# A change to a kernel

A Trainium2 kernel in raw Bass. Each change is traced through the code before it is run; then its result is given, and at the end why.

## The inputs

The reference program's inputs, by name, type and shape:

~~~text
L0_attn_x: float32 [2, 4096, 256]
L0_attn_W_in: float32 [256, 1288]
L0_attn_conv_w: float32 [768, 4]
L0_attn_conv_b: float32 [768]
L0_attn_dt_bias: float32 [8]
L0_attn_A_log: float32 [8]
L0_attn_D_skip: float32 [8]
L0_attn_rms_w: float32 [512]
L0_attn_W_out: float32 [512, 256]
L0_attn_glu_w: float32 [256, 512]
L0_attn_glu_b: float32 [512]
L0_attn_ln_w: float32 [256]
L0_attn_ln_b: float32 [256]
L0_ffn_input_ids: int32 [2, 128]
L0_ffn_gate_w: float32 [16, 256]
L0_ffn_gate_b: float32 [16]
L0_ffn_w13: float32 [16, 256, 256]
L0_ffn_w2: float32 [16, 256, 128]
L0_ffn_w13_s: float32 [256, 256]
L0_ffn_w2_s: float32 [256, 128]
L0_c: float32 [2, 256]
L0_wmod: float32 [256, 1536]
~~~

## The kernel

This version passes the check below. Parts that the changes do not touch are left out, as marked.

~~~python
from contextlib import ExitStack
import numpy as np
import concourse.bass as bass
from concourse import mybir
ALU = mybir.AluOpType
ACT = mybir.ActivationFunctionType
F32 = mybir.dt.float32
F32R = mybir.dt.float32r
P = 128
NB = 2
SEQ = 4096
D = 256
# ... lines 13 to 23 left out
NE = 16
# ... lines 25 to 28 left out
CH = GROUP // P
STEPS = SEQ // GROUP
MGROUP = 512
MT = MGROUP // P
# ... lines 33 to 38 left out
EW = KD * 2 * INTER + D
CAP = SEQ * NB + P
ROWS = NE * CAP + NE * P
TILES = NB * SEQ // P
BLOCKS = NB * SEQ * TOPK // P + NE
PAIRS = BLOCKS // 2
MAGIC = 12582912.0
KEPT = 13
RW = D + 2
U32 = mybir.dt.uint32
I32 = mybir.dt.int32
def build(nc, t, x2_dram, h_dram, h2_dram, par_dram, cs_dram, xs_dram, ys_dram, out):
    ctx = ExitStack()
    def sb(name, shape, dt=F32):
        return ctx.enter_context(nc.sbuf_tensor(name, shape, dt))
    taken = []
    def sem(name):
        taken.append(nc.alloc_semaphore(name=name))
        return taken[-1]
# ... lines 58 to 60 left out
            def _(sp):
                for semaphore, per_step in counts[0::3]:
                    sp.sem_inc(semaphore, per_step)
            @block.vector
            def _(dve):
                for semaphore, per_step in counts[1::3]:
                    dve.sem_inc(semaphore, per_step)
            @block.gpsimd
            def _(pool):
                for semaphore, per_step in counts[2::3]:
                    pool.sem_inc(semaphore, per_step)
# ... lines 72 to 76 left out
    with ctx:
        bank = [ctx.enter_context(nc.psum_tensor(f"bank{n}", [P, 512], F32)) for n in range(8)]
        mod = [sb(f"mod{b}", [P, 4, KD]) for b in range(NB)]
        gate_b_row = [sb(f"gb_row{b}", [P, D]) for b in range(NB)]
        ident = sb("ident", [P, P])
        minus_half = sb("minus_half", [P, MT])
        gate_ln = sb("gate_ln", [P, NB, 2, D])
        run = sb("run", [P, NE])
        sparse = ExitStack()
        expert_tiles = []
        def tables():
            expert_tiles.extend([sb("shared_hi", [P, EW], F32R), sb("shared_lo", [P, EW], F32R),
                                 sb("x2_kept", [P, KEPT * MT, D])])
            expert_tiles.extend(sparse.enter_context(nc.sbuf_tensor(name, shape, dt)) for name, shape, dt in (
                ("wh", [P, NE, EW], F32R), ("wl", [P, NE, EW], F32R), ("rows_at", [1, PAIRS, 2], I32),
                ("weights_at", [1, PAIRS, 2], I32)))
            return expert_tiles
# ... lines 94 to 96 left out
        sh, sl, x2, wh, wl, rows_at, weights_at = expert_tiles
# ... lines 98 to 104 left out
def stand_alone(eng, counter):
    eng.sem_inc(counter, 1)
def prepare_tokens(nc, sem, t, mod, gate_b_row, gate_ln, ident, minus_half, bank, win, wout, wglu, after, far, convw,
# ... lines 108 to 110 left out
    ALL = CHUNKS * H
    XBUF = 4
    with ExitStack() as ctx:
        def sb(name, shape, dt=F32):
            return ctx.enter_context(nc.sbuf_tensor(name, shape, dt))
        def two(name, shape, dt=F32):
# ... lines 117 to 124 left out
        raw = [sb(f"raw_w{n}", [P, cols]) for n, cols in enumerate((IN_COLS, IN_COLS, KI * D, KD * 2 * D))]
# ... lines 126 to 135 left out
        st = two("pst", [P, MT, 6])
# ... lines 137 to 142 left out
        sums = sb("sums", [P, PIECES, ALL // P, P], F32R)
# ... lines 144 to 149 left out
            sem("p_" + n) for n in ("cond_in", "wmod_in", "ident_in", "lnw_in", "silu_done", "wide_done", "cols_ps",
                                    "gates_ps", "mod_done", "half_done"))
# ... lines 152 to 154 left out
        hi_done = sem("pw_hi")
# ... lines 156 to 165 left out
        stored = [sem(f"p_stored{n}") for n in range(2)]
        link = sem("p_link")
# ... lines 168 to 184 left out
        consts = [(w_dt, "W_dt"), (rms, "rms_w"), (upto, "upto"), (after_raw, "after"), (far_raw, "far"), (convw, "conv_w"),
                  (convb, "conv_b"), (dtb, "dt_bias"), (negA, "A_log"), (dcol, "D_col"), (glub, "glu_b")] + route_consts
        CONSTS = 16 * len(consts)
        ones = route_consts[0][0]
# ... lines 189 to 191 left out
        with nc.Block() as block:
# ... lines 193 to 199 left out
                def store(n):
                    sp.wait_ge(hT_done, KD * (n + 1))
                    sp.dma_start(rows(h_dram[0], n).rearrange("s p k t -> p k s t"),
                                 hT[n % 2][:, :, :].rearrange("p k (s t) -> p k s t", t=GROUP)
                                 ).then_inc(stored[n % 2], 16)
# ... lines 205 to 345 left out
                def then_wait(ins):
                    links[0] += 1
                    ins.then_inc(link, 1)
                    dve.wait_ge(link, links[0])
# ... lines 350 to 461 left out
            def _(pool):
                pool.wait_ge(half_done, 1)
                for n in range(GROUPS):
                    pool.wait_ge(eps_done, n + 1)
                    pool.tensor_tensor(rs[n % 2][:, :], rs[n % 2][:, :], minus_half[:, :], ALU.pow
                                       ).then_inc(root_done, 1)
def mixer(nc, sem, prime, clear_semaphores, tables, t, mod, gate_b_row, gate_ln, ident, minus_half, bank, run, h_dram, h2_dram, par_dram,
          cs_dram, x2_dram, xs_dram):
    with ExitStack() as ctx:
        inner = ctx.enter_context(ExitStack())
        def sb(name, shape, dt=F32):
            return inner.enter_context(nc.sbuf_tensor(name, shape, dt))
        def both(name, shape, dt=F32):
            return [sb(f"{name}{b}", shape, dt) for b in range(NB)]
        def kept(name, shape, dt=F32):
            return ctx.enter_context(nc.sbuf_tensor(name, shape, dt, side="right"))
        def both_kept(name, shape, dt=F32):
            return [kept(f"{name}{b}", shape, dt) for b in range(NB)]
        counts = []
# ... lines 481 to 485 left out
        win = [sb(f"win_{h}", [P, KD, IN_COLS], F32R) for h in ("hi", "lo")]
        wout = [sb(f"wout_{h}", [P, KI, D], F32R) for h in ("hi", "lo")]
        wglu = [sb(f"wglu_{h}", [P, KD, 2 * D], F32R) for h in ("hi", "lo")]
        after = sb("after", [P, P], F32R)
# ... lines 490 to 494 left out
        ones = kept("ones", [P, P])
# ... lines 496 to 500 left out
        prepare_tokens(nc, sem, t, mod, gate_b_row, gate_ln, ident, minus_half, bank, win, wout, wglu, after, far,
                       convw, convb, skip_w, glub,
                       [(ones, "ones"), (earlier, "earlier"), (gatew, "gate_w"), (gateb, "gate_b"), (slot0, "slot0"),
                        (tail_of, "tail_of")], h_dram, par_dram, cs_dram)
# ... lines 505 to 511 stand in the diff
        hTh = both("hTh", [P, KD, GROUP], F32R)
        hTl = both("hTl", [P, KD, GROUP], F32R)
        zs = both("zs", [P, CH, DI])
        xc = both("xc", [P, MC, TAPS - 1 + GROUP])
# ... lines 516 to 533 left out
        h2 = [[kept(f"h2_{b}{p}", [P, KD, GROUP]) for p in range(2)] for b in range(NB)]
# ... lines 535 to 544 left out
        val = kept("val", [P, MT, NE])
# ... lines 546 to 549 left out
        with nc.Block() as block:
            @block.sync
            def _(sp):
                sp.dma_start(dec[0][0:EROWS, 0, :, :], t["minus_head"]).then_inc(set_in, 16)
            @block.scalar
            def _(act):
                act.wait_ge(set_in, 16)
                for c in range(CH):
                    act.activation(ends_i[c][:, :, :], dec[0][0:EROWS, 0, :, :], ACT.Copy)
            @block.gpsimd
            def _(pool):
                for b in range(NB):
                    pool.memset(state[b][:, :], 0.0)
                    pool.memset(xc[b][:, :, GROUP:GROUP + TAPS - 1], 0.0)
                pool.memset(best[:, :, :], 3.0e38)
                pool.memset(run[:, :], 0.0)
# ... lines 566 to 591 left out
        st_done = sems("st_done", CH)
# ... lines 593 to 607 left out
        tanh_done = sems("tanh_done", 1)
        ag_done = sems("ag_done", 1)
        y2_done = sems("y2_done", 1)
        y2T_ps = sems("y2T_ps", 1)
# ... lines 612 to 616 left out
        stored = sems("x2_stored", 16)
# ... lines 618 to 622 left out
        h2_done = sems("h2_done", 1)
        h2_stored = sems("h2_stored", 16)
# ... lines 625 to 627 left out
        rows_done = sems("rows_done", 1)
# ... lines 629 to 640 left out
        prime(counts)
        held_dve = sem("held_dve")
        held_pool = sem("held_pool")
# ... lines 644 to 650 stand in the diff
            return not isinstance(value, int) or value > 0
        def up_to(value, top):
            return min(value, top) if isinstance(value, int) else value
        def turn_x2(pe, b, g, p):
            pe.wait_ge(xn_done[b], g + 1)
            pe.wait_ge(yTl_done[1 - b], up_to(CH * (g + b) + 1, CH * (STEPS + 1)))
            pe.wait_ge(tanh2_done[b], g)
            xn = sg[b][:, :, :].rearrange("p k t -> p (k t)")
            for k in range(KD):
                for c in range(CH):
                    last = pe.transpose(Q(1 - b, 0)[:, k * GROUP + c * P:k * GROUP + (c + 1) * P],
                                        xn[:, c * D + k * P:c * D + (k + 1) * P], ident[:, :])
            last.then_inc(xT2_ps[b], 1)
        def logits(pe, b, g, p):
            pe.wait_ge(h2_done[b], g + 1)
            for c in range(CH):
                for k in range(KD):
                    last = pe.matmul(Q(1 - b, 0)[:, c * NE:(c + 1) * NE], h2[b][p][:, k, c * P:(c + 1) * P],
                                     gatew[:, k, :], start=(k == 0), stop=(k == KD - 1))
            last.then_inc(logit_ps[b], 1)
        def turn_rows(pe, b, g, p):
            pe.wait_ge(h2_done[b], g + 1)
            pe.wait_ge(st_done[b], up_to(CH * (g + 3), CH * (STEPS + 1)))
            pe.wait_ge(rows_done[b], g)
            if b == 1:
                pe.wait_ge(pos_read, g + 1)
            for c in range(CH):
                for k in range(KD):
# ... lines 679 to 690 stand in the diff
                pe.matmul(POS[:, (c + 1) * NE:MT * NE].rearrange("p (c e) -> p c e", e=NE), ones[:, :],
                          mask[:, c, :].unsqueeze(1).to_broadcast([P, MT - 1 - c, NE]),
                          start=False, stop=False, skip_group_check=True)
            pe.matmul(POS[:, 0:MT * NE].rearrange("p (c e) -> p c e", e=NE), ones[:, :],
                      run[:, :].unsqueeze(1).to_broadcast([P, MT, NE]),
                      start=False, stop=True, skip_group_check=True).then_inc(pos_ps, 1)
        def normalize(act, b, g, p):
            act.wait_ge(nmr_done[b], g + 1)
            xn = sg[b][:, :, :].rearrange("p k t -> p (k t)")
            for c in range(CH):
                last = act.activation(xn[:, c * D:(c + 1) * D], xr[b][:, c, :], ACT.Identity,
                                      bias=nmr[b][:, c:c + 1], scale=rs[b][:, c:c + 1])
            last.then_inc(xn_done[b], 1)
        def modulate(act, b, g, p):
            act.wait_ge(xT2_ps[b], g + 1)
            act.wait_ge(h2_stored[b], 16 * g)
            if above_zero(g - 1):
                act.wait_ge(rows_ps[b], g - 1)
            for k in range(KD):
                last = act.activation(h2[b][p][:, k, :], Q(1 - b, 0)[:, k * GROUP:(k + 1) * GROUP], ACT.Identity,
                                      bias=mod[b][:, 3, k:k + 1], scale=mod[b][:, 2, k:k + 1])
            last.then_inc(h2_done[b], 1)
        def score_tanh(act, b, g, p):
            act.wait_ge(logit_ps[b], g + 1)
            if above_zero(g - 1):
                act.wait_ge(placed_done, g - 1)
            act.activation(score[p][:, CH * b:CH * (b + 1), :].rearrange("p c e -> p (c e)"),
                           Q(1 - b, 0)[:, 0:CH * NE], ACT.Tanh, scale=0.5).then_inc(tanh2_done[b], 1)
        def copy_rows(act, b, g, p):
            act.wait_ge(rows_ps[b], g + 1)
            act.wait_ge(placed_done, g + 1)
            if g > 1:
                act.wait_ge(scattered[b], SENT * (g - 1))
            for k in range(TOPK):
                act.activation(rows[b][:, :, k, 0:D], Q(b, 3)[:, :].rearrange("p (c d) -> p c d", c=CH), ACT.Copy)
            act.activation(rows[b][:, :, :, D:RW], tail_of[:, CH * b:CH * (b + 1), :, :], ACT.Copy
                           ).then_inc(rows_done[b], 1)
        def shift_of_norm3(dve, b, g, p):
            dve.wait_ge(root3[b], g + 1)
            dve.scalar_tensor_tensor(nmr[b][:, :], mv[b][:, :, 0], -1.0, rs[b][:, :], ALU.mult, ALU.mult
                                     ).then_inc(nmr_done[b], 1)
        def choose(dve, g, p):
            n = [0]
            def then_wait(ins):
                n[0] += 1
                ins.then_inc(chosen_link, 1)
                dve.wait_ge(chosen_link, CHOSEN * g + n[0])
# ... lines 738 to 756 left out
            then_wait(dve.tensor_reduce(wsum[:, :], wsel[:, :, :], mybir.AxisListType.X, ALU.add))
            then_wait(dve.reciprocal(wsum[:, :], wsum[:, :]))
            then_wait(dve.scalar_tensor_tensor(wsel[:, :, :], wsel[:, :, :], ROUTE_SCALE,
                                               wsum[:, :].unsqueeze(2).to_broadcast([P, MT, NE]),
# ... lines 761 to 767 stand in the diff
            def then_wait(ins):
                n[0] += 1
                ins.then_inc(placed_link, 1)
                dve.wait_ge(placed_link, PLACED * g + n[0])
            dve.wait_ge(pos_read, g + 1)
            then_wait(dve.tensor_tensor(val[:, :, :], val[:, :, :], mask[:, :, :], ALU.mult))
# ... lines 774 to 795 left out
        def scatter(pool, b, g, p, part):
            if part.start == 0:
                pool.wait_ge(rows_done[b], g + 1)
# ... lines 799 to 805 left out
        def halves(eng, half):
            def step(i, p, chosen, sent, last=False):
                half((1, i), (0, i), (1, i - 1), soon=None if last else (0, i + 1), routed=(0, i - 1, 1 - p), chosen=(i - 2, p) if chosen else None,
                     copied=(1, i - 3, 1 - p) if sent else None, sent=(0, i - 3, 1 - p) if sent else None)
# ... lines 810 to 816 stand in the diff
            half((0, 2), (1, 1), (0, 1), soon=(1, 2))
            step(2, 0, False, False)
            step(3, 1, True, False)
            for i in range(4, STEPS):
# ... lines 821 to 827 stand in the diff
                sp.dma_start(xs_dram[NE * CAP:ROWS, :], t["pads"][NE * P:2 * NE * P, :]).then_inc(spare, 16)
                def step(dram, b, i):
                    return dram[b, bass.ds(i - 1, 1)].rearrange("o p c d -> p (o c) d")
                def load_h(b, i):
# ... lines 832 to 835 left out
                    sp.dma_start(hT[b][i % 2][:, :, :], step(h_dram[0], b, i)).then_inc(hT_in[b], 16)
# ... lines 837 to 844 left out
                def load_ends(b, i, c):
                    sp.wait_ge(dec_ps[1 - b], CH * (i - 1 + b) + c + 1)
                    ends = cs_dram[b, bass.ds(i - 1, 1), c].rearrange("o p h i -> (o p) h i")
# ... lines 848 to 851 left out
                def load_again(b, i):
                    sp.wait_ge(stored[b], 16 * i)
                    sp.wait_ge(xn_done[b], i)
                    sp.dma_start(xr[b][:, :, :], step(t["x"], b, i)).then_inc(xr_in[b], 16)
                def store(b, i):
                    sp.wait_ge(xo_done[b], i + 1)
                    sp.dma_start(step(x2_dram, b, i), xr[b][:, :, :]).then_inc(stored[b], 16)
# ... lines 859 to 865 stand in the diff
                        load_again(*second)
                    if first:
                        load_par(*first)
                        for c in range(CH):
# ... lines 870 to 878 stand in the diff
                def project_xbc(b, i, pair):
# ... lines 880 to 887 left out
                    if pair == 2:
                        pe.wait_ge(tanh_done[b], i)
# ... lines 890 to 998 left out
                def transpose_y2(b, i):
                    pe.wait_ge(y2_done[b], i + 1)
                    pe.wait_ge(tanh_done[b], i + 1)
                    for c in range(CH):
                        for k in range(KD):
# ... lines 1004 to 1016 stand in the diff
                        x_by_token(*second, 0)
# ... lines 1018 to 1025 stand in the diff
                        glu(*tail)
                    if second:
                        exponents(*second, 1)
                    if first:
                        project_xbc(*first, 0)
                    if second:
                        b_by_token(*second)
                    if tail:
# ... lines 1034 to 1039 stand in the diff
                        within(*second, 0)
                        from_state(*second, 1)
# ... lines 1042 to 1049 left out
                    if first:
                        project_z(*first, 0)
# ... lines 1052 to 1057 stand in the diff
                    act.wait_ge(hT_in[b], 16 * (i + 1))
                    act.wait_ge(z_ps[b], CH * i)
                    act.activation(hTh[b][:, :, :], hT[b][i % 2][:, :, :], ACT.Copy).then_inc(hTh_done[b], 1)
# ... lines 1061 to 1117 left out
                def split_y1(b, i):
                    act.wait_ge(y1_done[b], i + 1)
                    act.wait_ge(glu_ps[1 - b], i + b)
                    act.activation(y1h[:, :, :], y1[b][:, :, :], ACT.Copy).then_inc(y1h_done[b], 1)
                def halve_and_tanh(b, i):
# ... lines 1123 to 1127 left out
                                       bias=glub[:, m:m + 1], scale=0.5)
                    for m in range(KD):
# ... lines 1130 to 1136 stand in the diff
                    if routed:
                        normalize(act, *routed)
# ... lines 1139 to 1142 left out
                    if routed:
                        modulate(act, *routed)
                    if second:
                        silu_xbc(*second, 2)
# ... lines 1147 to 1156 stand in the diff
                        copy_b(*second)
                    if first:
                        copy_xbc(*first, 0)
# ... lines 1160 to 1178 left out
                    if first:
                        start_conv(*first, 2)
# ... lines 1181 to 1186 stand in the diff
                    n = MC * (TAPS - 1) * i
                    if pair == 0:
# ... lines 1189 to 1191 left out
                    for tap in range(TAPS - 1):
                        for m in (2 * pair, 2 * pair + 1):
                            if tap > 0:
                                dve.wait_ge(tap_done[b], n + (pair * (TAPS - 1) + tap - 1) * 2 + m % 2 + 1)
                            dve.scalar_tensor_tensor(cv[b][:, m, :], xc[b][:, m, tap:tap + GROUP],
                                                     convw[:, m, tap:tap + 1], cv[b][:, m, :],
                                                     ALU.mult, ALU.add).then_inc(tap_done[b], 1)
# ... lines 1199 to 1290 left out
                def norm3_aggr(b, i):
                    dve.wait_ge(ln3[b], 3 * i + 1)
                    stand_alone(dve, held_dve)
                    for c in range(CH):
                        last = dve.bn_aggr(mv[b][:, c, :], st[b][:, c, :])
# ... lines 1296 to 1302 stand in the diff
                        add_h(*tail)
                    if second:
# ... lines 1305 to 1307 left out
                    if second:
                        for c in range(CH):
                            times_dt(*second, c)
# ... lines 1311 to 1316 stand in the diff
                        gated(*tail)
                    if tail:
# ... lines 1319 to 1341 left out
                        norm3_aggr(*tail)
                    if first:
# ... lines 1344 to 1350 stand in the diff
                    pool.wait_ge(ln2[b], 3 * i + 3)
                    root(pool, rs[b][:, :], CH).then_inc(root2[b], 1)
# ... lines 1353 to 1355 left out
                def split_h(b, i):
                    pool.wait_ge(hTh_done[b], i + 1)
                    pool.wait_ge(z_ps[b], CH * i)
                    pool.tensor_tensor(hTl[b][:, :, :], hT[b][i % 2][:, :, :], hTh[b][:, :, :].bitcast(F32),
                                       ALU.subtract).then_inc(hTl_done[b], 1)
# ... lines 1361 to 1370 left out
                def split_y1(b, i):
                    pool.wait_ge(y1h_done[b], i + 1)
                    pool.wait_ge(y1_done[b], i + 1)
                    pool.tensor_tensor(y1l[:, :, :], y1[b][:, :, :], y1h[:, :, :].bitcast(F32),
                                       ALU.subtract).then_inc(y1l_done[b], 1)
                def shift_x(b, i):
                    pool.wait_ge(xr_in[b], 16 * (i + 1))
                    pool.tensor_tensor(xr[b][:, :, :], xr[b][:, :, :],
                                       gate_ln[:, b, 1, :].unsqueeze(1).to_broadcast([P, CH, D]),
                                       ALU.add).then_inc(xb_done[b], 1)
# ... lines 1381 to 1387 stand in the diff
                        root_norm3(pool, *routed)
                    if sent:
                        scatter(pool, *sent, slice(0, 2))
# ... lines 1391 to 1393 left out
                    if soon:
                        split_h(*soon)
                    if tail:
# ... lines 1397 to 1404 stand in the diff
                        root_norm2(*tail)
# ... lines 1406 to 1409 left out
                        root_y(*second, 1)
# ... lines 1411 to 1556 stand in the diff
                for b in range(NB):
                    pool.wait_ge(scattered[b], SENT * STEPS)
# ... lines 1559 to 1567 left out
def blocks(nc, sem, ident, bank, wh, wl, rows_at, weights_at, xs_dram, ys_dram, x2, x2_dram):
# ... lines 1569 to 1571 left out
    REASON = "the tables hold rows of the block list and offsets of the 16 experts, built from counts"
    with ExitStack() as ctx:
        def several(n, name, shape, dt=F32):
            return [ctx.enter_context(nc.sbuf_tensor(f"{name}{b}", shape, dt)) for b in range(n)]
# ... lines 1576 to 1597 left out
        with nc.Block() as block:
            @block.sync
            def _(sp):
                def row_of(u):
                    _, at = nc.values_load_multi_w_load_instructions(
                        rows_at[0:1, u, :], [mybir.EngineType.SP],
                        min_val=0, max_val=ROWS - P, skip_runtime_bounds_check_because=REASON)
# ... lines 1605 to 1621 left out
            def _(pe):
# ... lines 1623 to 1629 left out
                def up(u, n):
# ... lines 1631 to 1635 left out
                    for k in range(KD):
                        cols = bass.ds(at[u][n] + k * 2 * INTER, 2 * INTER)
# ... lines 1638 to 1649 left out
                def down(u):
# ... lines 1651 to 1654 left out
                    for n in range(2):
                        cols = bass.ds(at[u][n] + KD * 2 * INTER, D)
# ... lines 1657 to 1659 left out
                def bases(u):
                    _, offsets = nc.values_load_multi_w_load_instructions(
# ... lines 1662 to 1778 left out
def combine(nc, sem, gate_b_row, ident, bank, sh, sl, kept, h2_dram, x2_dram, ys_dram, out):
# ... lines 1780 to 1783 left out
    with ExitStack() as ctx:
        def several(n, name, shape, dt=F32):
            return [ctx.enter_context(nc.sbuf_tensor(f"{name}{b}", shape, dt)) for b in range(n)]
# ... lines 1787 to 1826 left out
                def store(g):
                    b, j = divmod(g, MSTEPS)
                    sp.wait_ge(o_done, 2 * (g + 1))
                    sp.dma_start(out[b, j * MGROUP:(j + 1) * MGROUP, :].rearrange("(c p) d -> p c d", p=P),
                                 x2[g]).then_inc(o_out, 16)
# ... lines 1832 to 1963 left out
    pads = np.zeros((2 * NE * P, RW), np.float32)
# ... lines 1965 to 2023 left out
    h2_dram = nc.dram_tensor("h2_dram", (NB, STEPS, P, KD, GROUP), F32, kind="Internal").ap()
    xs_dram = nc.dram_tensor("xs_dram", (ROWS, RW), F32, kind="Internal").ap()
# ... lines 2026 to 2029 left out
~~~

## The check

Each version is built for the chip and then run in the instruction-level simulator with its race detector on. The run must end, and the outputs must be finite and agree with the reference within bounds. A version can fail by a data race, a semaphore race, a deadlock, NaN or inf, wrong values, a read of memory that it has not written, or a refusal by the build. The simulator fills memory that was never written with NaN and refuses most reads of bytes that still belong to an earlier tile.

## Change 1, to the kernel above

~~~diff
--- before.py
+++ after.py
@@ -505,7 +505,7 @@
         clear_semaphores()
         par = both("par", [P, PARS, CH, H])
         xr = both_kept("xr", [P, CH, D])
-        st = both("st", [P, CH, 6])
+        st = both_kept("st", [P, CH, 6])
         mv = both_kept("mv", [P, CH, 2])
         rs = both_kept("rs", [P, CH])
         hT = [[sb(f"hT_{b}{p}", [P, KD, GROUP]) for p in range(2)] for b in range(NB)]
@@ -644,7 +644,26 @@
         scattered = [sem(f"scattered{b}") for b in range(NB)]
         spare = sem("spare")
         SENT = 16 * CH * TOPK
-        EARLY = 5
+        inner.close()
+        sh, sl, kept_x2, wh, wl, rows_at, weights_at = tables()
+        RAW = 11
+        EARLY = 4
+        early_raws_in = sem("p_early_raws_in")
+        N = STEPS
+        small = {name: sb("p_" + name, shape, dt) for name, shape, dt in (
+            ("first", [P, 3], F32), ("pad0", [P, NE], F32), ("padded", [P, NE], F32), ("sums0", [P, NE], F32),
+            ("sums1", [P, NE], F32), ("under", [P, 3, NE], F32), ("below", [P, 3, NE], F32), ("expert", [P, 3], F32),
+            ("past", [P, 3], F32), ("cols", [P, 2, 3], F32), ("pad_at", [1, NE], I32))}
+        first, pad0, padded, sums0, sums1, under, below, expert, past, cols, pad_at = small.values()
+        sums = (sums0, sums1)
+        room = kept_x2[:, :, :].rearrange("p n d -> p (n d)")
+        raw = [room[:, r * EW:(r + 1) * EW] for r in range(RAW)]
+        pads = room[:, RAW * EW:RAW * EW + NE * RW].rearrange("p (e r) -> p e r", r=RW)
+        first_raws_in, last_raws_in, pads_in = sem("p_first_raws_in"), sem("p_last_raws_in"), sem("p_pads_in")
+        hi_done, lo_done, consts, run_done, count_ps, pad_done, cols_done, rows_ready, link, padding = (
+            sem("p_" + n) for n in ("hi_done", "lo_done", "consts", "run_done", "count_ps", "pad_done", "cols_done",
+                                    "rows_ready", "link2", "padding"))
+        REASON = "the table holds the first free row of each expert, built from counts"
         def Q(b, n):
             return bank[4 * b + n]
         def above_zero(value):
@@ -679,12 +698,17 @@
                     last = pe.transpose(Q(b, 3)[:, c * D + k * P:c * D + (k + 1) * P],
                                         h2[b][p][:, k, c * P:(c + 1) * P], ident[:, :])
             last.then_inc(rows_ps[b], 1)
+        def place_bank(g):
+            return Q(0, 2) if g >= STEPS - 1 else Q(1, 3)
         def positions(pe, g, p):
             pe.wait_ge(mask_set, g + 1)
             pe.wait_ge(placed_done, g)
-            pe.wait_ge(rows_done[1], g)
-            pe.wait_ge(st_done[1], up_to(CH * (g + 2), CH * (STEPS + 1)))
-            POS = Q(1, 3)
+            if g >= STEPS - 1:
+                pe.wait_ge(tanh_done[0], STEPS + 1)
+            else:
+                pe.wait_ge(rows_done[1], g)
+                pe.wait_ge(st_done[1], up_to(CH * (g + 2), CH * (STEPS + 1)))
+            POS = place_bank(g)
             pe.matmul(POS[:, 0:MT * NE], earlier[:, :], mask[:, :, :].rearrange("p c e -> p (c e)"),
                       start=True, stop=False, skip_group_check=True)
             for c in range(MT - 1):
@@ -761,7 +785,7 @@
                                                ALU.mult, ALU.mult))
         def read_positions(dve, g, p):
             dve.wait_ge(pos_ps, g + 1)
-            dve.tensor_tensor(val[:, :, :], Q(1, 3)[:, 0:MT * NE].rearrange("p (c e) -> p c e", e=NE),
+            dve.tensor_tensor(val[:, :, :], place_bank(g)[:, 0:MT * NE].rearrange("p (c e) -> p c e", e=NE),
                               slot0[:, :, :], ALU.add).then_inc(pos_read, 1)
         def assign(dve, g, p):
             n = [0]
@@ -810,7 +834,8 @@
                 half(None if last else (0, i + 1), (1, i), (0, i), soon=None if last else (1, i + 1),
                      routed=(1, i - 1, 1 - p),
                      placed=(i - 2, p) if chosen else None, copied=(0, i - 2, p) if chosen else None,
-                     sent=(1, i - 3, 1 - p) if sent else None, late=(0, i - 2, p) if last else None)
+                     sent=(1, i - 3, 1 - p) if sent else None, late=(0, i - 2, p) if last else None,
+                     picked=(i - 1, 1 - p) if last else None)
             half(None, None, None, soon=(0, 1))
             half((0, 1), None, None, soon=(1, 1))
             half((1, 1), (0, 1), None, soon=(0, 2))
@@ -821,7 +846,7 @@
                 step(i, i % 2, True, True)
             n = STEPS
             step(n, 0, True, True, True)
-            half(None, None, (1, n), routed=(0, n, 0), chosen=(n - 1, 1), early=(1, n - 2, 0))
+            half(None, None, (1, n), routed=(0, n, 0), located=(n - 1, 1))
         with nc.Block() as block:
             @block.sync
             def _(sp):
@@ -859,7 +884,7 @@
                 def store_h2(b, g, p):
                     sp.wait_ge(h2_done[b], g + 1)
                     sp.dma_start(step(h2_dram, b, g), h2[b][p][:, :, :]).then_inc(h2_stored[b], 16)
-                def half(first, second, tail, soon=None, routed=None, chosen=None, placed=None, copied=None, sent=None, early=None, late=None):
+                def half(first, second, tail, soon=None, routed=None, chosen=None, placed=None, copied=None, sent=None, late=None, picked=None, located=None):
                     if soon:
                         load_h(*soon)
                     if second:
@@ -870,9 +895,42 @@
                             load_ends(*first, c)
                     if routed:
                         store_h2(*routed)
-                    if tail:
+                    if tail and not located:
                         store(*tail)
                 halves(sp, half)
+                def load_raw(r):
+                    if r < EARLY:
+                        sp.dma_start(raw[r], t["experts"][r]).then_inc(early_raws_in, 16)
+                    elif r < RAW:
+                        sp.dma_start(raw[r], t["experts"][r]).then_inc(first_raws_in, 16)
+                    else:
+                        sp.wait_ge(lo_done, r - RAW + 1)
+                        sp.dma_start(raw[r % RAW], t["experts"][r]).then_inc(last_raws_in, 16)
+                for r in range(EARLY):
+                    load_raw(r)
+                sp.wait_ge(y2T_ps[1], N + 1)
+                for tile, name in ((first, "block_first"), (pad0, "pad0")):
+                    sp.dma_start(tile[:, :], t[name]).then_inc(consts, 16)
+                for r in range(EARLY, RAW):
+                    load_raw(r)
+                sp.dma_start(pads[:, :, :], t["pads"][0:NE * P, :].rearrange("(e p) r -> p e r", p=P)).then_inc(pads_in, 16)
+                store(1, N)
+                sp.wait_ge(h2_done[1], N + 1)
+                sp.dma_start(h2_dram[1, N - 1:N].rearrange("o p c d -> p (o c) d"), h2[1][0][:, :, :]
+                             ).then_inc(h2_stored[1], 16)
+                for r in range(RAW, NE + 1):
+                    load_raw(r)
+                sp.wait_ge(pads_in, 16)
+                sp.wait_ge(pad_done, 1)
+                _, pad_rows = nc.values_load_multi_w_load_instructions(
+                    pad_at[0:1, :], [mybir.EngineType.SP],
+                    min_val=0, max_val=NE * CAP - P, skip_runtime_bounds_check_because=REASON)
+                for e in range(NE):
+                    sp.dma_start(xs_dram[bass.ds(pad_rows[e], P), :], pads[:, e, :]).then_inc(padding, 16)
+                for b in range(NB):
+                    sp.wait_ge(stored[b], 16 * (N + 1))
+                    sp.wait_ge(h2_stored[b], 16 * (N + 1))
+                sp.wait_ge(padding, 16 * NE)
                 sp.wait_ge(spare, 16)
             @block.tensor
             def _(pe):
@@ -1004,13 +1062,15 @@
                             last = pe.transpose(Q(b, 1)[:, c * D + k * P:c * D + (k + 1) * P],
                                                 y1[b][:, k, c * P:(c + 1) * P], ident[:, :])
                     last.then_inc(y2T_ps[b], 1)
-                def half(first, second, tail, soon=None, routed=None, chosen=None, placed=None, copied=None, sent=None, early=None, late=None):
+                def half(first, second, tail, soon=None, routed=None, chosen=None, placed=None, copied=None, sent=None, late=None, picked=None, located=None):
                     if second:
                         project_z(*second, 1)
                     if tail:
                         project_out(*tail)
                     if second:
                         exponents(*second, 0)
+                    if located:
+                        positions(pe, *located)
                     if routed:
                         turn_x2(pe, *routed)
                     if second:
@@ -1018,8 +1078,8 @@
                         x_by_token(*second, 1)
                     if tail:
                         state_add(*tail, 1)
-                    if early:
-                        turn_rows(pe, *early)
+                    if located:
+                        turn_rows(pe, 1, STEPS - 2, 0)
                     if routed:
                         logits(pe, *routed)
                     if tail:
@@ -1034,6 +1094,8 @@
                         transpose_y2(*tail)
                     if copied:
                         turn_rows(pe, *copied)
+                    if located:
+                        turn_rows(pe, 0, STEPS - 1, 1)
                     if second:
                         from_state(*second, 0)
                         state_add(*second, 0)
@@ -1052,6 +1114,20 @@
                     if second:
                         transpose_y(*second, 1)
                 halves(pe, half)
+                turn_rows(pe, 1, N - 1, 1)
+                turn_x2(pe, 1, N, 0)
+                logits(pe, 1, N, 0)
+                positions(pe, N, 0)
+                turn_rows(pe, 0, N, 0)
+                pe.wait_ge(run_done, 1)
+                pe.matmul(bank[4][:, 0:NE], ones[:, :], run[:, :], start=True, stop=True).then_inc(count_ps, 1)
+                turn_rows(pe, 1, N, 0)
+                pe.wait_ge(cols_done, 1)
+                for n in range(2):
+                    for j in range(3):
+                        last = pe.matmul(bank[5 + n][0:1, j * P:(j + 1) * P], cols[:, n, j:j + 1], ident[:, :],
+                                         start=True, stop=True)
+                last.then_inc(rows_ready, 1)
             @block.scalar
             def _(act):
                 def split_h(b, i):
@@ -1130,7 +1206,7 @@
                         last = act.activation(sg[b][:, m, :], Q(b, 2)[:, m * GROUP:(m + 1) * GROUP], ACT.Tanh,
                                               bias=glub[:, KD + m:KD + m + 1], scale=0.5)
                     last.then_inc(tanh_done[b], 1)
-                def half(first, second, tail, soon=None, routed=None, chosen=None, placed=None, copied=None, sent=None, early=None, late=None):
+                def half(first, second, tail, soon=None, routed=None, chosen=None, placed=None, copied=None, sent=None, late=None, picked=None, located=None):
                     if second:
                         silu_z(*second, 1)
                         silu_xbc(*second, 1)
@@ -1147,10 +1223,12 @@
                         decays(*second, 0)
                     if routed:
                         score_tanh(act, *routed)
-                    if early:
-                        copy_rows(act, *early)
+                    if located:
+                        copy_rows(act, 1, STEPS - 2, 0)
                     if tail:
                         halve_and_tanh(*tail)
+                    if located:
+                        copy_rows(act, 0, STEPS - 1, 1)
                     if second:
                         decays(*second, 1)
                     if second:
@@ -1181,6 +1259,25 @@
                         silu_xbc(*first, 0)
                         silu_z(*first, 0)
                 halves(act, half)
+                def high(r):
+                    if r < EARLY:
+                        act.wait_ge(early_raws_in, 16 * EARLY)
+                    elif r < RAW:
+                        act.wait_ge(first_raws_in, 16 * (RAW - EARLY))
+                    else:
+                        act.wait_ge(last_raws_in, 16 * (NE + 1 - RAW))
+                    act.activation(wh[:, r, :] if r < NE else sh[:, :], raw[r % RAW], ACT.Copy).then_inc(hi_done, 1)
+                normalize(act, 1, N, 0)
+                copy_rows(act, 1, N - 1, 1)
+                modulate(act, 1, N, 0)
+                score_tanh(act, 1, N, 0)
+                for r in range(0, 6):
+                    high(r)
+                copy_rows(act, 0, N, 0)
+                high(6)
+                copy_rows(act, 1, N, 0)
+                for r in range(7, NE + 1):
+                    high(r)
             @block.vector
             def _(dve):
                 def conv(b, i, pair):
@@ -1296,7 +1393,7 @@
                     last.then_inc(ln3[b], 1)
                     dve.wait_ge(ln3[b], 3 * i + 2)
                     dve.tensor_scalar(rs[b][:, :], mv[b][:, :, 1], EPS, None, ALU.add).then_inc(ln3[b], 1)
-                def half(first, second, tail, soon=None, routed=None, chosen=None, placed=None, copied=None, sent=None, early=None, late=None):
+                def half(first, second, tail, soon=None, routed=None, chosen=None, placed=None, copied=None, sent=None, late=None, picked=None, located=None):
                     if routed:
                         shift_of_norm3(dve, *routed)
                     if tail:
@@ -1311,6 +1408,9 @@
                             times_end(*second, c)
                     if chosen:
                         choose(dve, *chosen)
+                    if located:
+                        read_positions(dve, *located)
+                        assign(dve, *located)
                     if placed:
                         assign(dve, *placed)
                     if tail:
@@ -1344,7 +1444,53 @@
                         conv(*first, 1)
                     if chosen:
                         read_positions(dve, *chosen)
+                    if picked:
+                        choose(dve, *picked)
                 halves(dve, half)
+                links = [0]
+                def then_wait(ins):
+                    links[0] += 1
+                    ins.then_inc(link, 1)
+                    dve.wait_ge(link, links[0])
+                def low(r):
+                    hi, lo = (wh[:, r, :], wl[:, r, :]) if r < NE else (sh[:, :], sl[:, :])
+                    dve.wait_ge(hi_done, r + 1)
+                    dve.tensor_tensor(lo, raw[r % RAW], hi.bitcast(F32), ALU.subtract).then_inc(lo_done, 1)
+                shift_of_norm3(dve, 1, N, 0)
+                choose(dve, N, 0)
+                read_positions(dve, N, 0)
+                assign(dve, N, 0)
+                stand_alone(dve, run_done)
+                dve.wait_ge(consts, 32)
+                dve.wait_ge(count_ps, 1)
+                counts = bank[4][:, 0:NE]
+                dve.tensor_tensor(pad_at[0:1, :], counts[0:1, :], pad0[0:1, :], ALU.add).then_inc(pad_done, 1)
+                then_wait(dve.tensor_scalar(padded[:, :], counts, 1.0 / P, 127.0 / 256.0, ALU.mult, ALU.add))
+                then_wait(dve.tensor_scalar(padded[:, :], padded[:, :], MAGIC, None, ALU.add))
+                then_wait(dve.tensor_scalar(sums[0][:, :], padded[:, :], MAGIC, float(P), ALU.subtract, ALU.mult))
+                for n, step in enumerate((1, 2, 4, 8)):
+                    src, dst = sums[n % 2], sums[(n + 1) % 2]
+                    dve.tensor_copy(dst[:, 0:step], src[:, 0:step])
+                    then_wait(dve.tensor_tensor(dst[:, step:NE], src[:, step:NE], src[:, 0:NE - step], ALU.add))
+                ends = sums[0][:, :].unsqueeze(1).to_broadcast([P, 3, NE])
+                then_wait(dve.tensor_tensor(under[:, :, :], ends, first[:, :].unsqueeze(2).to_broadcast([P, 3, NE]),
+                                            ALU.is_le))
+                then_wait(dve.tensor_tensor(below[:, :, :], under[:, :, :], ends, ALU.mult))
+                then_wait(dve.tensor_reduce(expert[:, :], under[:, :, :], mybir.AxisListType.X, ALU.add))
+                then_wait(dve.tensor_reduce(past[:, :], below[:, :, :], mybir.AxisListType.X, ALU.max))
+                then_wait(dve.tensor_tensor(past[:, :], first[:, :], past[:, :], ALU.subtract))
+                then_wait(dve.scalar_tensor_tensor(cols[:, 0, :], expert[:, :], float(CAP), past[:, :],
+                                                   ALU.mult, ALU.add))
+                dve.tensor_scalar(cols[:, 1, :], expert[:, :], float(NE - 1), float(EW), ALU.min, ALU.mult
+                                  ).then_inc(cols_done, 1)
+                for r in range(3, 8):
+                    low(r)
+                dve.wait_ge(rows_ready, 1)
+                row = [bank[5 + n][0:1, 0:BLOCKS].rearrange("o (u n) -> o u n", n=2) for n in range(2)]
+                dve.tensor_copy(rows_at[0:1, :, :], row[0])
+                dve.tensor_copy(weights_at[0:1, :, :], row[1])
+                for r in range(8, NE + 1):
+                    low(r)
             @block.gpsimd
             def _(pool):
                 def root_norm2(b, i):
@@ -1381,7 +1527,7 @@
                 def after_new_state(b, i):
                     pool.wait_ge(st_done[b], CH * i + 2)
                     stand_alone(pool, held_pool)
-                def half(first, second, tail, soon=None, routed=None, chosen=None, placed=None, copied=None, sent=None, early=None, late=None):
+                def half(first, second, tail, soon=None, routed=None, chosen=None, placed=None, copied=None, sent=None, late=None, picked=None, located=None):
                     if tail:
                         decay_state(*tail, 1)
                     if routed:
@@ -1397,8 +1543,9 @@
                         shift_x(*tail)
                     if sent:
                         scatter(pool, *sent, slice(2, 8))
-                    if early:
-                        scatter(pool, *early, slice(0, EARLY))
+                    if located:
+                        scatter(pool, 1, STEPS - 2, 0, slice(0, 8))
+                        scatter(pool, 0, STEPS - 1, 1, slice(0, 4))
                     if second:
                         decay_state(*second, 0)
                     if tail:
@@ -1411,146 +1558,8 @@
                     if late:
                         scatter(pool, *late, slice(0, 8))
                 halves(pool, half)
-        inner.close()
-        sh, sl, kept_x2, wh, wl, rows_at, weights_at = tables()
-        RAW = 11
-        N = STEPS
-        small = {name: sb("p_" + name, shape, dt) for name, shape, dt in (
-            ("first", [P, 3], F32), ("pad0", [P, NE], F32), ("padded", [P, NE], F32), ("sums0", [P, NE], F32),
-            ("sums1", [P, NE], F32), ("under", [P, 3, NE], F32), ("below", [P, 3, NE], F32), ("expert", [P, 3], F32),
-            ("past", [P, 3], F32), ("cols", [P, 2, 3], F32), ("pad_at", [1, NE], I32))}
-        first, pad0, padded, sums0, sums1, under, below, expert, past, cols, pad_at = small.values()
-        sums = (sums0, sums1)
-        room = kept_x2[:, :, :].rearrange("p n d -> p (n d)")
-        raw = [room[:, r * EW:(r + 1) * EW] for r in range(RAW)]
-        pads = room[:, RAW * EW:RAW * EW + NE * RW].rearrange("p (e r) -> p e r", r=RW)
-        first_raws_in, last_raws_in, pads_in = sem("p_first_raws_in"), sem("p_last_raws_in"), sem("p_pads_in")
-        hi_done, lo_done, consts, run_done, count_ps, pad_done, cols_done, rows_ready, link, padding = (
-            sem("p_" + n) for n in ("hi_done", "lo_done", "consts", "run_done", "count_ps", "pad_done", "cols_done",
-                                    "rows_ready", "link2", "padding"))
-        REASON = "the table holds the first free row of each expert, built from counts"
-        with nc.Block() as block:
-            @block.sync
-            def _(sp):
-                def load_raw(r):
-                    if r < RAW:
-                        sp.dma_start(raw[r], t["experts"][r]).then_inc(first_raws_in, 16)
-                    else:
-                        sp.wait_ge(lo_done, r - RAW + 1)
-                        sp.dma_start(raw[r % RAW], t["experts"][r]).then_inc(last_raws_in, 16)
-                for tile, name in ((first, "block_first"), (pad0, "pad0")):
-                    sp.dma_start(tile[:, :], t[name]).then_inc(consts, 16)
-                for r in range(RAW):
-                    load_raw(r)
-                sp.dma_start(pads[:, :, :], t["pads"][0:NE * P, :].rearrange("(e p) r -> p e r", p=P)).then_inc(pads_in, 16)
-                sp.wait_ge(h2_done[1], N + 1)
-                sp.dma_start(h2_dram[1, N - 1:N].rearrange("o p c d -> p (o c) d"), h2[1][0][:, :, :]
-                             ).then_inc(h2_stored[1], 16)
-                for r in range(RAW, NE + 1):
-                    load_raw(r)
-                sp.wait_ge(pads_in, 16)
-                sp.wait_ge(pad_done, 1)
-                _, pad_rows = nc.values_load_multi_w_load_instructions(
-                    pad_at[0:1, :], [mybir.EngineType.SP],
-                    min_val=0, max_val=NE * CAP - P, skip_runtime_bounds_check_because=REASON)
-                for e in range(NE):
-                    sp.dma_start(xs_dram[bass.ds(pad_rows[e], P), :], pads[:, e, :]).then_inc(padding, 16)
-                for b in range(NB):
-                    sp.wait_ge(stored[b], 16 * (N + 1))
-                    sp.wait_ge(h2_stored[b], 16 * (N + 1))
-                sp.wait_ge(padding, 16 * NE)
-            @block.scalar
-            def _(act):
-                def high(r):
-                    if r < RAW:
-                        act.wait_ge(first_raws_in, 16 * RAW)
-                    else:
-                        act.wait_ge(last_raws_in, 16 * (NE + 1 - RAW))
-                    act.activation(wh[:, r, :] if r < NE else sh[:, :], raw[r % RAW], ACT.Copy).then_inc(hi_done, 1)
-                normalize(act, 1, N, 0)
-                copy_rows(act, 0, N - 1, 1)
-                modulate(act, 1, N, 0)
-                score_tanh(act, 1, N, 0)
-                copy_rows(act, 1, N - 1, 1)
-                for r in range(0, 6):
-                    high(r)
-                copy_rows(act, 0, N, 0)
-                for r in range(6, RAW):
-                    high(r)
-                copy_rows(act, 1, N, 0)
-                for r in range(RAW, NE + 1):
-                    high(r)
-            @block.tensor
-            def _(pe):
-                turn_rows(pe, 0, N - 1, 1)
-                turn_x2(pe, 1, N, 0)
-                logits(pe, 1, N, 0)
-                turn_rows(pe, 1, N - 1, 1)
-                positions(pe, N, 0)
-                turn_rows(pe, 0, N, 0)
-                pe.wait_ge(run_done, 1)
-                pe.matmul(bank[4][:, 0:NE], ones[:, :], run[:, :], start=True, stop=True).then_inc(count_ps, 1)
-                turn_rows(pe, 1, N, 0)
-                pe.wait_ge(cols_done, 1)
-                for n in range(2):
-                    for j in range(3):
-                        last = pe.matmul(bank[5 + n][0:1, j * P:(j + 1) * P], cols[:, n, j:j + 1], ident[:, :],
-                                         start=True, stop=True)
-                last.then_inc(rows_ready, 1)
-            @block.vector
-            def _(dve):
-                links = [0]
-                def then_wait(ins):
-                    links[0] += 1
-                    ins.then_inc(link, 1)
-                    dve.wait_ge(link, links[0])
-                def low(r):
-                    hi, lo = (wh[:, r, :], wl[:, r, :]) if r < NE else (sh[:, :], sl[:, :])
-                    dve.wait_ge(hi_done, r + 1)
-                    dve.tensor_tensor(lo, raw[r % RAW], hi.bitcast(F32), ALU.subtract).then_inc(lo_done, 1)
-                shift_of_norm3(dve, 1, N, 0)
-                assign(dve, N - 1, 1)
-                choose(dve, N, 0)
-                for r in range(0, 3):
-                    low(r)
-                read_positions(dve, N, 0)
-                assign(dve, N, 0)
-                stand_alone(dve, run_done)
-                dve.wait_ge(consts, 32)
-                dve.wait_ge(count_ps, 1)
-                counts = bank[4][:, 0:NE]
-                dve.tensor_tensor(pad_at[0:1, :], counts[0:1, :], pad0[0:1, :], ALU.add).then_inc(pad_done, 1)
-                then_wait(dve.tensor_scalar(padded[:, :], counts, 1.0 / P, 127.0 / 256.0, ALU.mult, ALU.add))
-                then_wait(dve.tensor_scalar(padded[:, :], padded[:, :], MAGIC, None, ALU.add))
-                then_wait(dve.tensor_scalar(sums[0][:, :], padded[:, :], MAGIC, float(P), ALU.subtract, ALU.mult))
-                for n, step in enumerate((1, 2, 4, 8)):
-                    src, dst = sums[n % 2], sums[(n + 1) % 2]
-                    dve.tensor_copy(dst[:, 0:step], src[:, 0:step])
-                    then_wait(dve.tensor_tensor(dst[:, step:NE], src[:, step:NE], src[:, 0:NE - step], ALU.add))
-                ends = sums[0][:, :].unsqueeze(1).to_broadcast([P, 3, NE])
-                then_wait(dve.tensor_tensor(under[:, :, :], ends, first[:, :].unsqueeze(2).to_broadcast([P, 3, NE]),
-                                            ALU.is_le))
-                then_wait(dve.tensor_tensor(below[:, :, :], under[:, :, :], ends, ALU.mult))
-                then_wait(dve.tensor_reduce(expert[:, :], under[:, :, :], mybir.AxisListType.X, ALU.add))
-                then_wait(dve.tensor_reduce(past[:, :], below[:, :, :], mybir.AxisListType.X, ALU.max))
-                then_wait(dve.tensor_tensor(past[:, :], first[:, :], past[:, :], ALU.subtract))
-                then_wait(dve.scalar_tensor_tensor(cols[:, 0, :], expert[:, :], float(CAP), past[:, :],
-                                                   ALU.mult, ALU.add))
-                dve.tensor_scalar(cols[:, 1, :], expert[:, :], float(NE - 1), float(EW), ALU.min, ALU.mult
-                                  ).then_inc(cols_done, 1)
-                for r in range(3, 8):
-                    low(r)
-                dve.wait_ge(rows_ready, 1)
-                row = [bank[5 + n][0:1, 0:BLOCKS].rearrange("o (u n) -> o u n", n=2) for n in range(2)]
-                dve.tensor_copy(rows_at[0:1, :, :], row[0])
-                dve.tensor_copy(weights_at[0:1, :, :], row[1])
-                for r in range(8, NE + 1):
-                    low(r)
-            @block.gpsimd
-            def _(pool):
                 root_norm3(pool, 1, N, 0)
-                scatter(pool, 1, N - 2, 0, slice(EARLY, 8))
-                scatter(pool, 0, N - 1, 1, slice(0, 8))
+                scatter(pool, 0, N - 1, 1, slice(4, 8))
                 scatter(pool, 1, N - 1, 1, slice(0, 8))
                 scatter(pool, 0, N, 0, slice(0, 8))
                 scatter(pool, 1, N, 0, slice(0, 8))
~~~

### Trace

1. Hunks, in order.
- `st` moves from `both` to `both_kept`.
- `inner.close()`, `tables()`, the small tiles, `raw`, `pads` and their semaphores move ahead of the main block. `EARLY` becomes 4 and `early_raws_in` is added.
- `place_bank` moves the position tables of steps 15 and 16 (`STEPS` taken as 16 for SEQ 4096 and GROUP 256) from Q(1,3) to Q(0,2). `positions` and `read_positions` follow.
- `halves` adds `picked` in the last step and `located` in the last half. `early` and the last half's `chosen` go.
- SP defers `store(1, N)` and takes over the expert loads, pad writes and final waits.
- PE, ACT, DVE and Pool each append their part of the old second block after `halves`. The second block and its boundary disappear.

2. Is each size and capacity sound? `room` holds 13*4*256 = 13312 words per partition. Eleven rows of EW plus 16*258 = 4128 must fit, which the unchanged code already requires, and EW = 768 gives 12576. `st` changes side and now outlives `inner.close()` (CH*6 words per copy). Space closes without a near limit being shown.

3. Can `positions(15)` collide in Q(0,2)? It waits `tanh_done[0]` >= STEPS+1 = 17. `halve_and_tanh(0,16)` belongs to the half before, and its activations read Q(0,2). The last half has no `first` or `second`, so no new projection of batch 0 is issued. `positions(16)` additionally waits `placed_done` >= 16, hence after `read_positions(15)` and `assign(15)`. The bank move closes on those waits.

4. Does `choose(15,1)` have its scores? `picked=(i-1, 1-p)` with i=16, p=0 gives (15,1). In the same half, `routed=(1,15,1)` makes ACT run `score_tanh(1,15,1)`. DVE runs `choose` last, after `assign(14,0)` from `placed`. PE's `positions(15)` opens the next half, waiting `mask_set` >= 16. `read_positions(15)` waits `pos_ps` >= 16 and `assign(15)` follows it. No cycle in the printed order.

5. Row copies in the last half. PE runs `turn_rows(1,14,0)` after `state_add(*tail, 1)`, where `st_done[1]` is waited to CH*17, the place the old `early` had. ACT's `copy_rows(1,14,0)` waits `scattered[1]` >= SENT*13, and `scatter(1,13,1)` is `sent` of the previous half. PE's `turn_rows(0,15,1)` stands after `transpose_y2`. ACT's `copy_rows(0,15,1)` waits `scattered[0]` >= SENT*14, met by the `late` scatter of (0,14). Pool's `scatter(0,15,1,slice(0,4))` is completed by `slice(4, 8)` after `halves`, so the parts cover 0..7 once. `scatter(1,14)` now runs `slice(0, 8)` whole. The count SENT*STEPS stays reachable.

6. Can Pool in that half hold up the copy it waits for? Its scatter of (0,15) waits ACT's `copy_rows`, which follows `halve_and_tanh(1,16)`. That needs glu and `y1l`. Pool's call of `split_y1` is in left-out lines, so its place cannot be shown. `root_norm2` comes after the scatter, but it serves the norm of the output. A cycle is not shown.

7. Tail order. PE's `turn_rows(1,15,1)` waits `rows_done[1]` >= 15, given by `copy_rows(1,14)`. ACT then runs `copy_rows(1,15,1)` with `scattered[1]` >= SENT*14, from the whole `scatter(1,14)`. `positions(16)`, the count matmul in bank 4 and the bank 5 and 6 matmuls keep `run_done` and `cols_done`. `store(1,16)` is issued once, late, and the final wait `16 * (N + 1)` holds it.

8. Now the new overlap: tables on bytes of live `inner` tiles. Raw rows 0..3 span words 1536..4607 from the table base if the three left tiles are packed in order, that is bytes 12288..24575. The first `inner` tiles are `win`, `wout` and so on. SP reaches these loads after `store_h2(0,16)`, which waits `h2_done[0]` >= 17. That needs `turn_x2` on PE, behind the last `project_z` and `project_out`. Later raws, `first` and `pad0` wait `y2T_ps[1]` >= 17. ACT writes `wh` only after `score_tanh(1,16)`, which follows all mixer work on PE. The exact addresses of the remaining tiles are in left-out lines; no race can be named.

9. Who writes each table row? ACT: `for r in range(0, 6)`, `high(6)`, `for r in range(7, NE + 1)`: rows 0..16, all of `wh` and `sh`. DVE: the appended code has `for r in range(3, 8): low(r)` and `for r in range(8, NE + 1): low(r)`. The removed block also had `for r in range(0, 3): low(r)` between `choose(dve, N, 0)` and `read_positions(dve, N, 0)`. Is that loop somewhere else, perhaps in `half`? The DVE `half` hunks add only `located` and `picked` lines. The appended hunk's header, 7 lines to 53, equals the 46 added lines printed, so nothing is hidden in it. Rows 0, 1 and 2 of `wl` have no writer.

10. Does the lost loop hang something? `lo_done` now reaches 5 + 9 = 14. SP waits `r - RAW + 1`, at most 6 for r=16. The reload of raw[0] at r=11 waits for 1, which is now `low(3)`. That one waits `hi_done` >= 4, so `high(0)` has read raw[0]. For r=14 the wait is 4, reached by `low(6)`, after `low(3)` read raw[3]; for r=16 it is 6, `low(8)`, after `low(5)`. No hang and no race arises: the three low parts are simply never computed.

11. Is the hole read? `blocks` receives `wl` and takes `cols = bass.ds(at[u][n] + k * 2 * INTER, 2 * INTER)`, with offsets from `weights_at` = expert*EW. Experts 0..2 with any tokens address words 0..3*EW-1 of the tables. The matmul lines themselves are left out, but `wl` is passed only for that use. Those bytes were never written as `wl`: they hold whatever mixer or preparation tile lay there, or the NaN fill. The low halves of three experts' weights are therefore read unwritten.

12. Weighing. Bank moves, scatter counts and reload waits hold. The overlap of tables with live tiles is a possible race only. The missing `low(0)`..`low(2)` is certain on every schedule. Forecast: the block stage reads `wl` rows that no instruction wrote, which should be refused as unwritten or stale memory; if the leftovers are accepted, the result would be wrong values or NaN.

Verdict before the run: it reads memory that it has not written, or goes out of bounds (chance of passing: 4 in 100).

### Result

The version read memory that it had not written, or went out of bounds.

~~~text
RuntimeError: Attempt to read data for sbuf tensor wl (id: 152) accessed memory that's potentially conflicting with
  - bg1 (line 473, 
~~~

## Trying a fix

Step 9 found this fault and step 11 its reader. The tensor `wl` (id 152) is read where bytes still belong to `bg1`, a tile made by the mixer's `sb` at line 473. The message is cut there. The repair must write rows 0 to 2; extending the first printed `low` loop keeps every existing wait.

~~~diff
--- before.py
+++ after.py
@@ -1484,5 +1484,5 @@
                 dve.tensor_scalar(cols[:, 1, :], expert[:, :], float(NE - 1), float(EW), ALU.min, ALU.mult
                                   ).then_inc(cols_done, 1)
-                for r in range(3, 8):
+                for r in range(0, 8):
                     low(r)
                 dve.wait_ge(rows_ready, 1)
~~~

All 17 low parts are written, and `lo_done` reaches 17, so each reload waits for exactly the `low` that read its raw slot. The loop stands after `cols_done`, so PE can continue and `high(0)` to `high(7)` depend on no reload. The writes come after `count_ps`, later than the removed loop stood. The remaining risk is a race or stale read in `blocks` or later, which this refusal might have hidden. Chance of passing: 88 in 100.

The patched version passed the check.

The pass confirms that the patch cures the fault: rows 0 to 2 of `wl` now have a writer (the patched version was not run on a chip). It also answers the forecast's doubt: the simulator found no race or stale read in the early raw loads. The patch keeps the whole move and adds no wait beyond those that `low` itself makes, but gives up the old place of `low(0)` to `low(2)` before `read_positions(dve, N, 0)`, another place to mend.

## Why change 1 failed

A consumer may read a table row only after some instruction has written it. The refusal to read bytes of an earlier tile is the checker's rule. Before the change, `for r in range(0, 3): low(r)` in the second block filled the rows that the other two loops leave out. By the code a chip would be harmed too: the low halves of the weights of experts 0 to 2 would be stale bytes, giving wrong products for their tokens.

The trace in hindsight. The trace's forecast of a refused read was right, and step 9 decided it by listing the rows that `low` writes. Its 46 added lines and step 10's 5 + 9 = 14 recount correctly. One number is false: step 8 says "bytes 12288..24575". With EW = 768, words 1536..4607 of four bytes each are bytes 6144..18431. Step 8 is also wrong that `score_tanh(1,16)` follows all mixer work on PE: it waits for `logits(pe, 1, N, 0)`, and PE still has `positions(pe, N, 0)` and two calls of `turn_rows` to run after it. Step 4 is wrong that `positions(15)` opens the last half on PE: `project_out(*tail)` stands before it. EW = 768 itself in steps 2 and 8 rests on an `INTER` that is not printed. Step 6 (place of Pool's `split_y1`), step 8 (tile addresses) and step 11 (matmul lines) rest on left-out lines. The patched version keeps the early raw loads, the bank moves and the scatter order, and repairs only a `low` loop, so the simulator found no fault in the doubts of steps 6 and 8 or in the bank move of step 3.

To carry over. When a block's body is moved and its loops are split between other work, list the indices each loop writes before and after, and compare the union with what the reader may index. A semaphore count that still satisfies every wait does not show that all rows were written.
